# A change to a kernel

A Trainium2 kernel in Tile. Each change is traced through the code before it is run; then its result is given, and at the end why.

## The kernel

This version passes the check below. Parts that the changes do not touch are left out, as marked.

~~~python
from contextlib import ExitStack
import concourse.bass as bass
import concourse.tile as tile
from concourse import mybir
from concourse.bass import ds, ts
from concourse.masks import make_identity
from concourse._compat import with_exitstack
F32 = mybir.dt.float32
I32 = mybir.dt.int32
AF = mybir.ActivationFunctionType
ALU = mybir.AluOpType
AX = mybir.AxisListType
P = 128
EPS = 1e-5
ORDER = (1, 5, 2, 6, 7, 3, 4)
NBIG = 32
RECIPROCALS_MIN, RECIPROCALS_MAX = 1e-20, 1e20
PARAMS = ["gn_w0", "gn_b0", "bq0", "bk0", "bv0", "bp0", "gn_w1", "gn_b1", "bq1", "bk1", "bv1", "bp1"]
@with_exitstack
def two_attention_blocks_kernel(
    ctx: ExitStack,
    tc: tile.TileContext,
# ... lines 23 to 27 left out
):
    nc = tc.nc
    B, C, T = x.shape
    KC = C // P
    HT = T // 2
    NS = T // P
    const = ctx.enter_context(tc.tile_pool(name="const", bufs=1))
    small = ctx.enter_context(tc.tile_pool(name="small", bufs=3))
    par = const.tile([P, 4 * len(PARAMS)], F32, name="par")
    nc.scalar.dma_start(par, params)
    gm = const.tile([P, 2, P], F32, name="gm")
    nc.scalar.dma_start(gm, gmat.rearrange("l p m -> p l m"))
    ident = const.tile([P, P], F32, name="ident")
    make_identity(nc, ident)
    ones = const.tile([P, P], F32, name="ones")
    nc.vector.memset(ones, 1.0)
    mhalf = const.tile([P, KC], F32, name="mhalf")
    nc.vector.memset(mhalf, -0.5)
    low_recs = const.tile([P, 2, P], F32, name="low_recs")
    nc.vector.memset(low_recs, 1.0)
    all_recs = const.tile([P, 2, P], F32, name="all_recs")
    nc.gpsimd.memset(all_recs, 0.0)
    def matmul(*args, **kw):
        tc.keep_in_program_order(nc.tensor.matmul(*args, **kw))
    def transpose(*args):
        tc.keep_in_program_order(nc.tensor.transpose(*args))
    def pcols(name):
        i = 4 * PARAMS.index(name)
        return par[:, i : i + 4]
    def pcol(name, c):
        return pcols(name)[:, c : c + 1]
    ubias = const.tile([P, KC], F32, name="ubias")
    obias = [const.tile([P, KC], F32, name=f"obias{i}") for i in range(2)]
    dram = ctx.enter_context(tc.tile_pool(name="dram", bufs=1, space=bass.MemoryType.DRAM))
    products = {n: dram.tile([C, C], F32, name=f"product_{n}") for n in "mz"}
    weights = {"q": w[0], "k": w[1], "v": w[2], "p": w[3], **products}
    class GroupNorm:
        def __init__(self, layer, uid, pinned=False):
            self.layer, self.uid, self.pinned = layer, uid, pinned
            self.mv = small.tile([P, KC, 2], F32, tag="mv", name=f"mv_{uid}")
            self.st = [None] * KC
        def half_stats(self, c, half, xh):
            if self.st[c] is None:
                self.st[c] = small.tile([P, 2, 6], F32, tag="bnst", bufs=8, name=f"bnst_{self.uid}_{c}")
            stats = nc.vector.bn_stats(self.st[c][:, half, :], xh)
            if self.pinned:
                tc.keep_in_program_order(stats)
        def end_stats(self, c):
            nc.vector.bn_aggr(self.mv[:, c, :], self.st[c])
        def stats(self, c, xt):
            for i in range(2):
                self.half_stats(c, i, xt[:, ts(i, HT)])
            self.end_stats(c)
        def group_mean(self, ps):
            mean, var = self.mv[:, :, 0], self.mv[:, :, 1]
            matmul(ps, gm[:, self.layer, :], mean, start=True, stop=True)
            self.gmean = small.tile([P, KC], F32, tag="gmean", name=f"gmean_{self.uid}")
            nc.vector.tensor_copy(self.gmean, ps)
            d = small.tile([P, KC], F32, tag="d", name=f"d_{self.uid}")
            nc.vector.tensor_sub(d, mean, self.gmean)
            d2 = small.tile([P, KC], F32, tag="d2", name=f"d2_{self.uid}")
            nc.vector.tensor_mul(d2, d, d)
            self.dv = small.tile([P, KC], F32, tag="dv", name=f"dv_{self.uid}")
            nc.vector.tensor_add(self.dv, d2, var)
        def affine(self, ps):
            matmul(ps, gm[:, self.layer, :], self.dv, start=True, stop=True)
            ve = small.tile([P, KC], F32, tag="ve", name=f"ve_{self.uid}")
            nc.vector.tensor_scalar(ve, ps, EPS, None, ALU.add)
            rstd = small.tile([P, KC], F32, tag="rstd", name=f"rstd_{self.uid}")
            nc.gpsimd.tensor_tensor(rstd, ve, mhalf, ALU.pow)
            self.s = small.tile([P, KC], F32, tag="s", bufs=4, name=f"s_{self.uid}")
            nc.gpsimd.tensor_tensor(self.s, rstd, pcols(f"gn_w{self.layer}"), ALU.mult)
            ms = small.tile([P, KC], F32, tag="ms", name=f"ms_{self.uid}")
            nc.gpsimd.tensor_tensor(ms, self.gmean, self.s, ALU.mult)
            self.b = small.tile([P, KC], F32, tag="b", bufs=4, name=f"b_{self.uid}")
            nc.gpsimd.tensor_tensor(self.b, pcols(f"gn_b{self.layer}"), ms, ALU.subtract)
        def apply(self, engine, dst, src, c):
            s, b = self.s[:, c : c + 1], self.b[:, c : c + 1]
            if engine is nc.scalar:
                tc.keep_in_program_order(nc.scalar.activation(dst, src, AF.Identity, bias=b, scale=s))
            else:
                engine.tensor_scalar(dst, src, s, b, ALU.mult, ALU.add)
    def left_sums(lo, hi, s124, add, sub):
        n = len(lo)
        s1, s2, s4 = ([f(j) for j in range(n)] for f in s124)
        a11, a21, a12, a22 = [l[0] for l in lo], [l[1] for l in lo], [h[0] for h in hi], [h[1] for h in hi]
        steps = [lambda j=j: add(s1[j], a21[j], a22[j]) for j in range(n)]
        steps += [lambda j=j: sub(s2[j], s1[j], a11[j]) for j in range(n)]
        steps += [lambda j=j: sub(a21[j], a11[j], a21[j]) for j in range(n)]
        steps += [lambda j=j: sub(s4[j], a12[j], s2[j]) for j in range(n)]
        return {1: a11, 2: a12, 3: s4, 4: a22, 5: s1, 6: s2, 7: a21}, steps
    def right_sums(lo, hi, t124, sub):
        n = len(lo)
        t1, t2, t4 = ([f(j) for j in range(n)] for f in t124)
        b11, b12, b21, b22 = [l[0] for l in lo], [l[1] for l in lo], [h[0] for h in hi], [h[1] for h in hi]
        steps = [lambda j=j: sub(t1[j], b12[j], b11[j]) for j in range(n)]
        steps += [lambda j=j: sub(t2[j], b22[j], t1[j]) for j in range(n)]
        steps += [lambda j=j: sub(b12[j], b22[j], b12[j]) for j in range(n)]
        steps += [lambda j=j: sub(t4[j], b21[j], t2[j]) for j in range(n)]
        return {1: b11, 2: b21, 3: b22, 4: t4, 5: t1, 6: t2, 7: b12}, steps
    def main_path(ctx):
        big = ctx.enter_context(tc.tile_pool(name="big", bufs=NBIG))
        wpool = ctx.enter_context(tc.tile_pool(name="wpool", bufs=3))
        upool = ctx.enter_context(tc.tile_pool(name="upool", bufs=1))
        rpool = ctx.enter_context(tc.tile_pool(name="rpool", bufs=2))
        rowpool = ctx.enter_context(tc.tile_pool(name="rows", bufs=3, space=bass.MemoryType.DRAM))
        spool = ctx.enter_context(tc.tile_pool(name="spill", bufs=2, space=bass.MemoryType.DRAM))
        ps_acc = ctx.enter_context(tc.tile_pool(name="ps_acc", bufs=2, space=bass.MemoryType.PSUM))
        def big_tile(name, shape=(P, T)):
            return big.tile(list(shape), F32, tag="big", name=name)
        def pair_tile(name):
            return big_tile(name, (P, 2, HT))
        def acc_tile(name):
            return ps_acc.tile([P, HT], F32, tag="acc", name=name)
        ps_pools = []
        ps_stack = ctx.enter_context(ExitStack())
        def psum_pools(stage, bufs):
            finish()
            ps_stack.close()
            ps_pools[:] = [
                ps_stack.enter_context(
                    tc.tile_pool(name=f"ps_{stage}_{n}", bufs=bufs, space=bass.MemoryType.PSUM)
                ) for n in "abc"
            ]
        def load_x(b, c, what):
            t = big_tile(f"{what}_{b}_{c}")
            nc.sync.dma_start(t, x[b, c * P : (c + 1) * P, :])
            return t
        background = []
        def run_background(n):
            for _ in range(min(n, len(background))):
                background.pop(0)()
        tail = []
        def finish():
            while tail:
                tail.pop(0)()
        def wino(uid, mm, done, middle=(6, 2, 5, 7), hooks=(), after=(), back=2):
# ... lines 165 to 167 left out
            def u_tile(what, i):
                return upool.tile([P, HT], F32, tag=f"{what}{i}", bufs=2 if what == "t" else 1, name=f"{what}{i}_{uid}")
            def upper(t, i, what):
                t[i] = u_tile(what, i)
                nc.vector.tensor_add(t[i], ps["b", i], t1[i])
            def step(p):
                n = bank[p]
                for i in range(2):
                    start = (n, i) not in ps
                    if start:
                        ps[n, i] = ps_pools["abc".index(n)].tile([P, HT], F32, tag="ps", name=f"ps{n}{i}_{uid}")
# ... lines 179 to 182 left out
                    elif p == 2:
                        done(i, 0, 0, ps["a", i], None)
                    elif p == 6:
                        upper(u2, i, "u")
# ... lines 187 to 201 left out
        wdram = {n: dram.tile([P, 7, 2, C // 2], F32, name=f"sums_{n}") for n in weights}
        def weight_factors(t):
            return {p: t[:, ORDER.index(p), :, :] for p in range(1, 8)}
        def prepare(n):
            t = wpool.tile([P, 7, 2, C // 2], F32, tag="w", name=f"prepare_{n}")
            half = lambda kh, mh: weights[n][ts(kh, C // 2), ts(mh, C // 2)].rearrange("(k p) m -> p k m", p=P)
            f = weight_factors(t)
            for p, kh, mh in ((1, 0, 0), (7, 0, 1), (4, 1, 1), (2, 1, 0)):
                nc.sync.dma_start(f[p], half(kh, mh))
            _, steps = left_sums(
                [(f[1], f[7])], [(f[2], f[4])], (lambda j: f[5], lambda j: f[6], lambda j: f[3]),
                lambda *a: tc.keep_in_program_order(nc.vector.tensor_add(*a)),
                lambda *a: tc.keep_in_program_order(nc.vector.tensor_sub(*a)),
            )
            return t, steps
        def keep(n, t):
            nc.sync.dma_start(wdram[n], t)
        wdram2 = {n: dram.tile([P, 7, 7, P], F32, name=f"sums2_{n}") for n in "qkm"}
        def keep2(n, t):
            u = wpool.tile([P, 4, 7, P], F32, tag="w", name=f"prepare2_{n}")
            quarter = lambda k, i: t[:, :, k, ts(i, P)]
            a11, a21, a12, a22 = quarter(0, 0), quarter(0, 1), quarter(1, 0), quarter(1, 1)
            s1, s2, s3, s4 = (u[:, i, :, :] for i in range(4))
            for dst, x, y, op in (
                (s1, a21, a22, ALU.add), (s2, s1, a11, ALU.subtract), (s3, a11, a21, ALU.subtract),
                (s4, a12, s2, ALU.subtract),
            ):
                tc.keep_in_program_order(nc.gpsimd.tensor_tensor(dst, x, y, op))
            for j, f in enumerate((a11, a12, s4, a22, s1, s2, s3)):
                nc.sync.dma_start(wdram2[n][:, :, j, :], f)
# ... lines 232 to 237 left out
        def load_weight():
            if uses:
                n = uses.pop(0)
                t = wpool.tile([P, 7 * C], F32, tag="w", name=f"w_{n[0]}_{len(uses)}")
# ... lines 242 to 250 left out
        def weight_part(n):
            name, t = loaded.pop(0)
            assert name == n
            return t
        def weight(n):
            return weight_factors(weight_part(n))
        def image_factors(h, uid, sub=nc.vector.tensor_sub):
            tiles = [pair_tile(f"t{i}_{uid}") for i in (1, 2, 4)]
            halves = lambda t: (t[:, :HT], t[:, HT:])
            return right_sums(
                [halves(t) for t in h[:2]], [halves(t) for t in h[2:]],
                [lambda j, t=t: t[:, j, :] for t in tiles], sub,
            )
        def by_channel(wf, hf, uid, done, **kw):
            def mm(p, i, ps, start):
                for k in range(2):
                    matmul(ps, wf[p][:, k, ts(i, P)], hf[p][k], start=start and k == 0, stop=k == 1, skip_group_check=True)
            wino(uid, mm, done, **kw)
        def by_token(wf, hf, name, **kw):
            out = [big_tile(f"{name}_{j}", (P, 2, C)) for j in range(NS // 2)]
            def mm(p, i, ps, start):
                for jj in range(2):
                    for k in range(2):
                        matmul(
                            ps[:, ts(jj, C // 2)], hf[p][k][:, ts(2 * i + jj, P)], wf[p][:, k, :],
                            start=start and (jj, k) == (0, 0), stop=(jj, k) == (1, 1), skip_group_check=True,
                        )
            def done(i, r, c, ps, u):
                dst = out[2 * c + i][:, :, ts(r, C // 2)]
                src = ps.rearrange("p (a b) -> p a b", a=2)
                if u is None:
                    nc.scalar.copy(dst, src)
                else:
                    nc.vector.tensor_add(dst, src, u.rearrange("p (a b) -> p a b", a=2))
            wino(name, mm, done, **kw)
            return out
        def biased(out, bias):
            def done(i, r, c, ps, u):
                oc = 2 * r + i
                dst = out[oc][:, ts(c, HT)]
                if u is None:
                    nc.scalar.activation(dst, ps, AF.Identity, bias=bias[:, oc : oc + 1])
                else:
                    nc.vector.scalar_tensor_tensor(dst, ps, bias[:, oc : oc + 1], u, ALU.add, ALU.add)
            return done
        def channel_tiles(name):
            return [big_tile(f"{name}_{c}") for c in range(KC)]
        def conv(wf, hf, bias, name, **kw):
            out = channel_tiles(name)
            by_channel(wf, hf, name, biased(out, bias), **kw)
            return out
        def inner_factors(hf, uid, pin=lambda ins: ins):
            f, steps = {}, []
            for p in ORDER:
                t = big_tile(f"inner{p}_{uid}", (P, 4, 2 * P))
                t1, t2, t3, t4 = (t[:, i, :] for i in range(4))
                b11, b12, b21, b22 = (hf[p][k][:, ts(i, 2 * P)] for k in range(2) for i in range(2))
                f[p] = {1: b11, 2: b21, 3: b22, 4: t4, 5: t1, 6: t2, 7: t3}
                def make(ops=((t1, b12, b11), (t2, b22, t1), (t3, b22, b12), (t4, b21, t2))):
                    for dst, x, y in ops:
                        pin(nc.gpsimd.tensor_tensor(dst, x, y, ALU.subtract))
                steps.append(make)
            return f, steps
        def query_factors(f, uid):
            t = big_tile(f"inner_{uid}", (P, 4, 2 * P))
            s1, s2, s3, s4 = (t[:, i, :] for i in range(4))
            a11, a21, a12, a22 = (f[k][:, ts(i, 2 * P)] for k in range(2) for i in range(2))
            for dst, x, y, op in (
                (s1, a21, a22, ALU.add), (s2, s1, a11, ALU.subtract), (s3, a11, a21, ALU.subtract),
                (s4, a12, s2, ALU.subtract),
            ):
                tc.keep_in_program_order(nc.gpsimd.tensor_tensor(dst, x, y, op))
            return {1: a11, 2: a12, 3: s4, 4: a22, 5: s1, 6: s2, 7: s3}
        def inner_steps(uid, parity, k, mm, add, y, x, extra, after7, final, early=()):
            ps, tmp = {}, {}
            def bank(n):
                ps[n] = ps_pools["abc".index(n)].tile([P, 2, 2 * P], F32, tag="ps", name=f"ps{n}_{uid}")[:, :k, :]
            def keep_tmp(what, tag):
                tmp[what] = upool.tile([P, 2, 2 * P], F32, tag=f"{tag}{parity}", name=f"{what}_{uid}")[:, :k, :]
                return tmp[what]
            def put(dst, n, at):
                if x is None:
                    (d,) = dst
                    nc.scalar.copy(d, ps[n])
                else:
                    add(dst, ps[n], x(*at))
            def step(j):
                if j == 1:
                    bank("a")
                    mm(ps["a"], 1, True)
                    bank("b")
                    nc.scalar.copy(ps["b"], ps["a"])
                elif j == 6:
                    mm(ps["b"], 6, False)
                    put([keep_tmp("u2", "u")], "b", (0, 1))
                    extra(0, 1, True, False)
                elif j == 2:
                    mm(ps["a"], 2, False)
                    put(y(0, 0), "a", (0, 0))
                    extra(0, 0, True, True)
                elif j == 5:
                    bank("c")
                    mm(ps["c"], 5, True)
                    put([keep_tmp("c5", "w")], "c", (1, 1))
                    extra(1, 1, True, False)
                elif j == 7:
                    mm(ps["b"], 7, False)
                    add(y(1, 1), ps["b"], [tmp["c5"]])
                    extra(1, 1, False, True)
                elif j == 3:
                    mm(ps["c"], 3, False)
                    add(y(0, 1), ps["c"], [tmp["u2"]])
                    extra(0, 1, False, True)
                elif j == 4:
                    mm(ps["b"], 4, False)
                    put(y(1, 0), "b", (1, 0))
                    extra(1, 0, True, True)
                run_background(1)
            step(1)
            finish()
            for g in early:
                g()
            for j in (6, 2, 5, 7):
                step(j)
            for g in after7:
                g()
            tail.extend([lambda: step(3), lambda: step(4)])
            tail.extend(final)
        def conv2(n, f, bias, name, hooks=(), after=()):
            out = channel_tiles(name)
            hooks = list(hooks)
            def blocks(places, r, cc):
                if len(places) == 2 and places[0][0] == places[1][0] and places[0][1] < places[1][1]:
                    t = out[2 * places[0][0] + r].rearrange("p (c q n) -> p c q n", c=2, q=2)
                    return [t[:, :, cc, :]]
                return [
                    out[2 * i + r].rearrange("p (c q n) -> p c q n", c=2, q=2)[:, c : c + 1, cc, :] for i, c in places
                ]
            def add(dst, ps, x):
                n = max(len(dst), len(x))
                for i in range(n):
                    d = dst[i] if len(dst) == n else dst[0][:, i : i + 1, :]
                    psi = ps[:, i : i + 1, :] if n > 1 else ps
                    xi = x[i] if len(x) == n else x[0][:, i : i + 1, :]
                    if isinstance(d, tuple):
                        d, oc = d
                        nc.vector.scalar_tensor_tensor(d, psi, bias[:, oc : oc + 1], xi, ALU.add, ALU.add)
                    else:
                        nc.vector.tensor_add(d, psi, xi)
            def more(dst, x, y, r, cc):
                (d,), (x,), (y,) = (blocks([at], r, cc) for at in (dst, x, y))
                nc.gpsimd.tensor_tensor(d, x, y, ALU.add)
            def biased_half(i, c):
                if bias is not None:
                    for r in range(2):
                        oc = 2 * i + r
                        t = out[oc][:, ts(c, HT)]
                        tc.keep_in_program_order(nc.scalar.activation(t, t, AF.Identity, bias=bias[:, oc : oc + 1]))
            def pair(s, products, y, x, final):
                def written(r, cc):
                    to = blocks(y, r, cc)
                    if s < 3 or bias is None:
                        return to
                    return [(t, 2 * i + r) for t, (i, _) in zip(to, y)]
                w = weights2[s // 2][:, (0, 2, 0, 1)[s] :]
                def mm(ps, j, start):
                    for i, p in enumerate(products):
                        matmul(ps[:, i, :], w[:, i, j - 1, :], f[p][j], start=start and i == 0, stop=True, skip_group_check=True)
                def extra(r, cc, read, done):
                    if products == (7,):
                        if read:
                            more((0, 1), (0, 1), (1, 1), r, cc)
                        if done:
                            more((1, 1), (1, 0), (1, 1), r, cc)
                inner_steps(
                    f"{name}_{s}", s % 2, len(products), mm, add, written, x and (lambda *at: blocks(x, *at)),
                    extra, hooks.pop(0) if hooks else (), final,
                )
            weights2 = [weight_part((n, 0))]
            pair(0, (1, 5), [(1, 0), (1, 1)], None, [])
            pair(1, (2, 6), [(0, 0), (0, 1)], [(1, 0), (1, 0)], [load_weight, lambda: biased_half(0, 0)])
            weights2.append(weight_part((n, 1)))
# ... lines 433 to 435 left out
        def reciprocals(total, uid, across, queue=nc.sync):
# ... lines 437 to 439 left out
            rc = rpool.tile([P, 2, P], F32, tag="rc", name=f"rc_{uid}")
            nc.vector.reciprocal(rc, sums)
            nc.vector.tensor_tensor(low_recs, low_recs, rc, ALU.min)
            nc.gpsimd.tensor_tensor(all_recs, all_recs, rc, ALU.add)
            rows = rowpool.tile([2, 4, P], F32, tag="rows", name=f"rows_{uid}")
            queue.dma_start(rows.rearrange("j i n -> i j n"), rc[0:P:32, :, :])
# ... lines 446 to 450 left out
            else:
                r = rpool.tile([P, HT], F32, tag="r", name=f"r_{uid}")
# ... lines 453 to 456 left out
        def attention0(b, q, k, v, a, extra):
            n = 0
            for hp in range(KC):
                for tb in (0, 1) if hp < KC - 1 else (1, 0):
# ... lines 461 to 463 left out
                    for s in range(NS):
                        sc = ps_pools[n % 3].tile([P, 2, HT], F32, tag="sc", name=f"sc_{uid}_{s}")
                        n += 1
                        for j in range(2):
                            matmul(
                                sc[:, j, :], k[hp][ts(j, 64), ts(s, P)], q[hp][ts(j, 64), ts(tb, HT)],
                                start=True, stop=True,
                            )
                        e = pair_tile(f"e_{uid}_{s}")
                        nc.scalar.activation(e, sc, AF.Exp, scale=(C // 8) ** -0.5)
                        if s == 1:
                            nc.vector.tensor_add(total, es[0], e)
                        elif s > 1:
                            nc.vector.tensor_add(total, total, e)
                        es.append(e)
                    for f in extra.pop(0) if extra else ():
                        f()
                    av = acc_tile(f"av_{uid}")
                    for s in range(NS):
                        for j in range(2):
                            matmul(
                                av[ts(j, 64), :], v[s // 2][:, s % 2, hp * P + j * 64 : hp * P + (j + 1) * 64],
                                es[s][:, j, :], start=(s == 0), stop=(s == NS - 1),
                            )
                    for f in extra.pop(0) if extra else ():
                        f()
                    dst = a[hp][:, ts(tb, HT)]
                    nc.scalar.copy(dst, av)
                    last = (hp, tb) == (KC - 1, 0)
                    r = reciprocals(total, uid, False, nc.scalar if last else nc.sync)
                    if not last:
                        nc.gpsimd.tensor_tensor(dst, dst, r, ALU.mult)
                    else:
                        scaled = lambda dst=dst, r=r: tc.keep_in_program_order(nc.vector.tensor_mul(dst, dst, r))
            assert not extra
            return scaled
        def scores1(b, gf, hf, uid):
            e = [big_tile(f"e_{uid}_{s}") for s in range(NS)]
            total = pair_tile(f"sum_{uid}")
            flat = total.rearrange("p a b -> p (a b)")
            scale = C**-0.5
            halves = lambda t: (t[:, :HT], t[:, HT:])
            ef = {p: [] for p in range(1, 8)}
            def part(j):
                def mm(p, i, ps, start):
                    for k in range(2):
                        matmul(
                            ps, hf[p][k][:, ts(2 * j + i, P)], gf[p][k], start=start and k == 0, stop=k == 1, skip_group_check=True
                        )
                def done(i, r, c, ps, u):
                    s = 4 * c + 2 * j + i
                    dst = e[s][:, ts(r, HT)]
                    if u is None:
                        nc.scalar.activation(dst, ps, AF.Exp, scale=scale)
                    else:
                        nc.vector.tensor_add(dst, ps, u)
                        nc.scalar.activation(dst, dst, AF.Exp, scale=scale)
                    if (r, c) == (1, 0):
                        if s == 0:
                            background.append(lambda: nc.gpsimd.tensor_copy(flat, e[0]))
                        else:
                            background.append(lambda: nc.vector.tensor_add(flat, flat, e[s]))
                    elif (r, c) == (0, 1):
                        background.append(lambda: nc.vector.tensor_add(flat, flat, e[s]))
                        if i == 1:
                            t = [pair_tile(f"t{n}_{uid}_{j}") for n in (1, 2, 4)]
                            fs, steps = right_sums(
                                [halves(e[2 * j + n]) for n in range(2)], [halves(e[4 + 2 * j + n]) for n in range(2)],
                                [lambda n, t=t: t[:, n, :] for t in t], nc.vector.tensor_sub,
                            )
                            for p in fs:
                                ef[p] += fs[p]
                            background.extend(steps)
                wino(f"sc_{uid}_{j}", mm, done, middle=(6, 2, 5, 7) if j else (2, 5, 6, 7))
            for j in range(2):
                part(j)
            return total, ef
        def scores1_twice(b, f, gf, gsteps, first, uid, stats):
            scale = C**-0.5
            e = {(c, cc, r): pair_tile(f"e_{uid}_{c}{cc}{r}") for r in range(2) for c in range(2) for cc in range(2)}
            total = pair_tile(f"sum_{uid}")
            parts = [pair_tile(f"sum{r}_{uid}") for r in range(2)]
            g2 = {1: first}
            def factors(p):
                g2[p] = query_factors(gf[p], f"{p}_{uid}")
            def blocks(at, r, cc):
                return [e[at[1], cc, at[0]][:, :, ts(r, 2 * P)]]
            def add(dst, ps, x):
                nc.vector.tensor_add(dst[0], ps, x[0])
            def more(engine, dst, x, y, r, cc):
                engine.tensor_tensor(blocks(dst, r, cc)[0], blocks(x, r, cc)[0], blocks(y, r, cc)[0], ALU.add)
            def exps(r, c):
                for cc in (1, 0):
                    nc.scalar.activation(e[c, cc, r], e[c, cc, r], AF.Exp, scale=scale)
            def add_up(r, c):
                on = lambda dst, x, y: lambda: tc.keep_in_program_order(nc.gpsimd.tensor_tensor(dst, x, y, ALU.add))
                if r == c:
                    return [on(parts[r], e[c, 0, r], e[c, 1, r])]
                return [
                    *(on(parts[r], parts[r], e[c, cc, r]) for cc in range(2)),
                    on(total[:, r, :], parts[r][:, 0, :], parts[r][:, 1, :]),
                ]
            def product(s, p, y, x, before, small, after7=(), final=()):
                def mm(ps, j, start):
                    for i in range(2):
                        matmul(
                            ps[:, i, :], f[p][j][:, ts(i, P)], g2[p][j], start=start and i == 0, stop=True, skip_group_check=True
                        )
                def extra(r, cc, read, written):
                    if p == 7:
                        if read:
                            more(nc.vector if (r, cc) == (0, 1) else nc.gpsimd, (0, 1), (0, 1), (1, 1), r, cc)
                        if written:
                            more(nc.vector if (r, cc) == (1, 0) else nc.gpsimd, (1, 1), (1, 0), (1, 1), r, cc)
                inner_steps(
                    f"{uid}_{s}", s % 2, 2, mm, add, lambda *at: blocks(y, *at), x and (lambda *at: blocks(x, *at)),
                    extra, after7, final, [lambda: background.extend(small), *(lambda q=q: factors(q) for q in before)],
                )
            product(0, 1, (1, 0), None, [2], stats[:3] + gsteps[:2])
            product(1, 2, (0, 0), (1, 0), [5], gsteps[2:4], (), [lambda: exps(0, 0)])
            product(2, 5, (1, 1), None, [6, 4], gsteps[4:])
            product(3, 6, (0, 1), (1, 0), [7, 3], add_up(0, 0) + stats[3:6])
            product(4, 7, (1, 0), (0, 1), [], stats[6:7])
            product(5, 3, (0, 1), (0, 1), [], stats[7:10], [lambda: exps(1, 1)], [lambda: exps(0, 1)])
            product(
                6, 4, (1, 0), (1, 0), [], stats[10:] + add_up(1, 1) + add_up(0, 1), (),
                [lambda: exps(1, 0), lambda: background.extend(add_up(1, 0) + steps)],
            )
            t = [[pair_tile(f"t{n}_{uid}_{cc}") for cc in range(2)] for n in (1, 2, 4)]
            engines = [nc.vector] * 4 + [nc.gpsimd] * 4
            fs, steps = right_sums(
                [(e[0, cc, 0], e[0, cc, 1]) for cc in range(2)], [(e[1, cc, 0], e[1, cc, 1]) for cc in range(2)],
                [lambda cc, n=n: t[n][cc] for n in range(3)],
                lambda *a: engines.pop(0).tensor_tensor(*a, ALU.subtract),
            )
            return total, {p: [x[:, i, :] for x in fs[p] for i in range(2)] for p in fs}
        def values1(b, zf, ef, r, xt, uid, hooks):
            def mm(p, i, ps, start):
                for k in range(4):
                    matmul(
                        ps, zf[p][k // 2][:, k % 2, ts(i, P)], ef[p][k], start=start and k == 0, stop=k == 3, skip_group_check=True
                    )
            def done(i, row, c, ps, u):
                oc = 2 * row + i
                o = upool.tile([P, HT], F32, tag="o", bufs=2, name=f"o_{uid}_{oc}_{c}")
                if u is None:
                    nc.vector.tensor_mul(o, ps, r[:, c, :])
                else:
                    nc.vector.tensor_add(o, ps, u)
                    nc.vector.tensor_mul(o, o, r[:, c, :])
                xh = xt[oc][:, ts(c, HT)]
                nc.vector.scalar_tensor_tensor(xh, o, obias[1][:, oc : oc + 1], xh, ALU.add, ALU.add)
                nc.sync.dma_start(out[b, oc * P : (oc + 1) * P, ts(c, HT)], xh)
            wino(f"av_{uid}", mm, done, middle=(2, 5, 6, 7), hooks=hooks, back=4)
        def raw(n, i):
            ts_ = [pair_tile(f"raw{n}_{h}") for h in range(2)]
            for kc in range(KC):
                nc.sync.dma_start(ts_[kc // 2][:, kc % 2, :], w[i, ts(kc, P), :])
            return [ts_[kc // 2][:, kc % 2, :] for kc in range(KC)]
        def ps_tile(n, name):
            return acc_tile(name) if n == "acc" else ps_pools["abc".index(n)].tile([P, HT], F32, tag="ps", name=name)
        def spread(f, n):
            for i in range(n):
                f(i, nc.scalar.copy if i % 2 else nc.vector.tensor_copy)
        def natural(wt, nm, banks):
            ts_ = [pair_tile(f"nat{nm}_{h}") for h in range(2)]
            t = [ts_[o // 2][:, o % 2, :] for o in range(KC)]
            pt = [ps_tile(banks[o // 2], f"tr_w{nm}_{o}") for o in range(KC)]
            for kc in range(KC):
                for o in range(KC):
                    transpose(pt[o][:, ts(kc, P)], wt[kc][:, ts(o, P)], ident)
            spread(lambda o, copy: tc.keep_in_program_order(copy(t[o], pt[o])), KC)
            return t
        def product(lhs, rhs, nm, hooks=()):
            hooks = dict(hooks)
            ts_ = [pair_tile(f"prod{nm}_{h}") for h in range(2)]
            for ic in range(KC):
                ps = ps_tile("a", f"ps_w{nm}_{ic}")
                for kc in range(KC):
                    matmul(ps, lhs[kc][:, ts(ic, P)], rhs[kc], start=(kc == 0), stop=(kc == KC - 1))
                    if ic * KC + kc in hooks:
                        hooks[ic * KC + kc]()
                nc.scalar.copy(ts_[ic // 2][:, ic % 2, :], ps)
                if ic % 2:
                    nc.sync.dma_start(
                        products[nm][ts(ic // 2, C // 2), :].rearrange("(kc p) o -> p kc o", p=P), ts_[ic // 2]
                    )
        def bias_products(lhs):
            n = len(lhs)
            ps = acc_tile("ps_bias")
            for kc in range(KC):
                for i, (m, vec) in enumerate(lhs):
                    matmul(ps[32 * i : 32 * i + 1, :], pcol(vec, kc), m[kc], start=(kc == 0), stop=(kc == KC - 1))
            row = big_tile("bias_rows")
            rows = dram.tile([n, C], F32, name="bias_rows_dram")
            for i in range(n):
                nc.vector.tensor_copy(row[32 * i : 32 * i + 1, :C], ps[32 * i : 32 * i + 1, :])
            nc.sync.dma_start(rows, row[0 : 32 * n : 32, :C])
            cols = const.tile([P, n, KC], F32, name="bias_cols")
            for i in range(n):
                nc.sync.dma_start(cols[:, i, :], rows[i].rearrange("(c p) -> p c", p=P))
            return [cols[:, i, :] for i in range(n)]
        def prologue():
            raw_k = raw("k", 5)
            raw_q = raw("q", 4)
            h0 = [load_x(0, c, "h0") for c in range(KC)]
            first = {n: prepare(n) for n in "vqk"}
            wk = natural(raw_k, "k", ("a", "b"))
            wq = natural(raw_q, "q", ("c", "acc"))
            norm = GroupNorm(0, "0_0", pinned=True)
            for c in range(KC):
                norm.stats(c, h0[c])
            hf, steps = image_factors(h0, "h0_0")
            def normed():
                norm.affine(acc_tile("gvar_0_0")[:, :KC])
                for c in range(KC):
                    norm.apply(nc.scalar if c % 2 else nc.gpsimd, h0[c], h0[c], c)
            product(
                wq, wk, "m", {6: lambda: norm.group_mean(acc_tile("gmean_0_0")[:, :KC]), 9: normed},
            )
# ... lines 684 to 695 left out
            norm1 = GroupNorm(0, "0_1")
            background.extend(lambda c=c: norm1.stats(c, x1[c]) for c in range(len(x1)))
            q = conv(weight_factors(first["q"][0]), hf, pcols("bq0"), "q0_0")
            keep2("q", first["q"][0])
# ... lines 700 to 707 left out
            norm1.group_mean(acc_tile("gmean_0_1")[:, :KC])
            product(wv, raw_p, "z")
            norm1.affine(acc_tile("gvar_0_1")[:, :KC])
            bias = bias_products([(wk, "bq1"), (raw_p, "bv1"), (raw_p0, "bv0")])
# ... lines 712 to 716 left out
            later.append([
                lambda: tc.keep_in_program_order(nc.vector.tensor_copy(ubias, bias[0])),
                lambda: tc.keep_in_program_order(nc.vector.tensor_add(obias[1], bias[1], pcols("bp1"))),
                lambda: tc.keep_in_program_order(nc.vector.tensor_add(obias[0], bias[2], pcols("bp0"))),
                load_weight,
            ])
# ... lines 723 to 726 left out
        def load_again(b, c, what):
            t = big_tile(f"{what}_{b}_{c}")
            nc.sync.dma_start(t, spills[b][c])
            return t
        def all_background():
            run_background(len(background))
        def begun(load, norm, b, what):
            t = [None] * KC
            def start(c):
                t[c] = load(b, c, what)
            return (
                t, [lambda c=c: start(c) for c in range(KC)],
                [lambda c=c: norm.apply(nc.scalar, t[c], t[c], c) for c in range(KC)],
            )
        def projection(b, af, xt, hooks=()):
            norm = GroupNorm(1, f"1_{b}", pinned=b > 0)
            stats, rest = [], []
            def residual(i, r, c, ps, u):
                oc = 2 * r + i
                xh = xt[oc][:, ts(c, HT)]
                tc.keep_in_program_order(
                    nc.vector.scalar_tensor_tensor(xh, ps, obias[0][:, oc : oc + 1], xh, ALU.add, ALU.add)
                )
                if (r, c) == (1, 1):
                    rest.append(lambda: tc.keep_in_program_order(nc.vector.tensor_add(xh, xh, u)))
                elif u is not None:
                    nc.vector.tensor_add(xh, xh, u)
                stats.append(lambda: norm.half_stats(oc, c, xh))
                if c == 1 - r:
                    stats.append(lambda: norm.end_stats(oc))
            def add_rest():
                for f in rest:
                    f()
            def store():
                spills[b] = spool.tile([KC, P, T], F32, tag="spill", name=f"spill_{b}")
                for c in range(KC):
                    nc.sync.dma_start(spills[b][c], xt[c])
# ... lines 764 to 766 left out
            )
            return norm, stats
        def norm_hooks(norm, uid):
            return [
                [], [all_background], [lambda: norm.group_mean(acc_tile(f"gmean_{uid}")[:, :KC])],
                [lambda: norm.affine(acc_tile(f"gvar_{uid}")[:, :KC])],
            ]
        def values(b, hf, hooks=()):
            inner, steps = inner_factors(hf, f"h0_{b}")
            background.extend(steps)
            norm = None
            if b + 1 < B:
                norm = GroupNorm(0, f"0_{b + 1}")
                for c in range(KC):
                    background.append(lambda c=c: norm.stats(c, load_x(b + 1, c, "ahead")))
            v = by_token(weight("v"), hf, f"v0_{b}", middle=(2, 5, 6, 7), hooks=hooks, back=4, after=[load_weight])
            return v, inner, norm
        def keys_and_queries(b, f, norm, hooks):
            k = conv2("k", f, None, f"k0_{b}", hooks)
            hooks = [[all_background], [], []]
            if norm:
                hooks[1].append(lambda: norm.group_mean(acc_tile(f"gmean_0_{b + 1}")[:, :KC]))
                hooks[2].append(lambda: norm.affine(acc_tile(f"gvar_0_{b + 1}")[:, :KC]))
            q = conv2("q", f, pcols("bq0"), f"q0_{b}", hooks)
            return q, k
        def layer1_scores(b, hf, inner, hooks=()):
            if inner:
                g = conv2("m", inner, ubias, f"g1_{b}", hooks)
            else:
                after = [load_weight, lambda: background.extend(gsteps)]
                g = conv(weight("m"), hf, ubias, f"g1_{b}", middle=(2, 5, 6, 7), back=4, after=after)
            stiles = [pair_tile(f"sg{i}_{b}") for i in (1, 2, 4)]
            halves = lambda t: (t[:, :HT], t[:, HT:])
            gf, gsteps = left_sums(
                [halves(t) for t in g[:2]], [halves(t) for t in g[2:]],
                [lambda j, t=t: t[:, j, :] for t in stiles], nc.vector.tensor_add, nc.vector.tensor_sub,
            )
            return gf, gsteps
        def layer1_rest(b, hf, inner, gf, gsteps, stats, hooks, ahead):
            if inner:
                first = query_factors(gf[1], f"1_1_{b}")
                total, ef = scores1_twice(b, inner, gf, gsteps, first, f"1_{b}", stats)
            else:
                total, ef = scores1(b, gf, hf, f"1_{b}")
            state = {}
            def sums():
                state["r"] = reciprocals(total, f"1_{b}", True)
# ... lines 814 to 826 left out
        for b in range(B):
# ... lines 828 to 840 left out
            a = channel_tiles(f"a0_{b}")
            here = lambda *t: tc.keep_in_program_order(nc.vector.tensor_sub(*t))
            af, steps = image_factors(a, f"a_{b}", here)
            if b > 0:
# ... lines 845 to 858 left out
            if b > 0:
                inner, sums2 = inner_factors(hf, f"h1_{b - 1}", tc.keep_in_program_order)
                for f in sums2:
                    f()
                norm1, stats = projection(b, af, xt, [scaled, steps[7]])
                gf, gsteps = layer1_scores(b - 1, hf, inner)
                _, _, mean, affine = norm_hooks(norm1, f"1_{b}")
                if b + 1 < B:
# ... lines 867 to 869 left out
                ahead = [loads, *([f] for f in applies)]
                layer1_rest(b - 1, hf, inner, gf, gsteps, stats, [[], mean, [], affine], ahead)
                if b + 1 < B:
                    hf, steps = image_factors(h, f"h0_{b + 1}")
# ... lines 874 to 876 left out
            elif B > 1:
                v, f, norm0 = values(1, hf, [[], [], [], [], [*steps[:7], scaled, steps[7]]])
                norm1, stats = projection(0, af, xt)
                hooks = norm_hooks(norm1, "1_0")
                hooks[0].append(lambda: background.extend(stats))
                q, k = keys_and_queries(1, f, norm0, hooks)
            else:
                for f in (*steps[:7], scaled, steps[7]):
                    f()
                all_background()
                norm1, stats = projection(0, af, xt)
                finish()
                background.extend(stats)
                for f in sum(norm_hooks(norm1, "1_0"), []):
                    f()
# ... lines 892 to 895 left out
        background.extend(steps)
        gf, gsteps = layer1_scores(B - 1, hf, None)
        layer1_rest(B - 1, hf, None, gf, gsteps, [], [[]] * 4, ())
        finish()
        good = small.tile([P, 2], F32, tag="good", name="good")
        for i, (t, op, limit, within) in enumerate(
            ((low_recs, ALU.min, RECIPROCALS_MIN, ALU.is_ge), (all_recs, ALU.add, RECIPROCALS_MAX, ALU.is_le))
        ):
            extreme = small.tile([P, 1], F32, tag="extreme", name=f"extreme{i}")
            nc.vector.tensor_reduce(extreme, t, AX.XY, op)
            nc.vector.tensor_scalar(good[:, i : i + 1], extreme, limit, None, within)
        both = small.tile([P, 1], F32, tag="both", name="both")
        nc.vector.tensor_mul(both, good[:, 0:1], good[:, 1:2])
        ps = acc_tile("ps_good")
        matmul(ps[0:1, 0:1], both, ones[:, 0:1], start=True, stop=True)
        nc.vector.tensor_scalar(flag, ps[0:1, 0:1], -1.0, float(P), ALU.mult, ALU.add)
    def general_path(b, ctx):
        imgs = ctx.enter_context(tc.tile_pool(name="gimg", bufs=1))
        qkpool = ctx.enter_context(tc.tile_pool(name="gqka", bufs=1))
        work = ctx.enter_context(tc.tile_pool(name="gwork", bufs=2))
        ps_sc = ctx.enter_context(tc.tile_pool(name="gps_sc", bufs=2, space=bass.MemoryType.PSUM))
        ps_acc = ctx.enter_context(tc.tile_pool(name="gps_acc", bufs=2, space=bass.MemoryType.PSUM))
        wpool = ctx.enter_context(tc.tile_pool(name="gw", bufs=2))
        def weight(n):
            t = wpool.tile([P, KC, C], F32, tag="w", name=f"g_w_{n}")
            nc.sync.dma_start(t, weights[n].rearrange("(kc p) o -> p kc o", p=P))
            return t
        def acc_tile(name):
            return ps_acc.tile([P, HT], F32, tag="acc", name=name)
        def normed(layer, xt):
            norm = GroupNorm(layer, f"general_{layer}")
            for c in range(KC):
                norm.stats(c, xt[c])
            norm.group_mean(acc_tile(f"g_gmean_{layer}")[:, :KC])
            norm.affine(acc_tile(f"g_gvar_{layer}")[:, :KC])
            h = [imgs.tile([P, T], F32, tag=f"h{c}", name=f"g_h{layer}_{c}") for c in range(KC)]
            for c in range(KC):
                norm.apply(nc.vector, h[c], xt[c], c)
            return h
        def by_channel(wt, h, biases, name):
            t = [qkpool.tile([P, T], F32, tag=f"{name}{oc}", name=f"g_{name}_{oc}") for oc in range(KC)]
            for oc in range(KC):
                for th in range(2):
                    ps = acc_tile(f"g_ps_{name}_{oc}_{th}")
                    for kc in range(KC):
                        nc.tensor.matmul(
                            ps, wt[:, kc, ts(oc, P)], h[kc][:, ts(th, HT)], start=(kc == 0), stop=(kc == KC - 1)
                        )
                    nc.vector.tensor_scalar(t[oc][:, ts(th, HT)], ps, biases[:, oc : oc + 1], None, ALU.add)
            return t
        def by_token(wt, h, name):
            t = qkpool.tile([P, NS, C], F32, tag="v", name=f"g_{name}")
            for s in range(NS):
                ps = acc_tile(f"g_ps_{name}_{s}")
                for kc in range(KC):
                    nc.tensor.matmul(ps, h[kc][:, ts(s, P)], wt[:, kc, :], start=(kc == 0), stop=(kc == KC - 1))
                nc.vector.tensor_copy(t[:, s, :], ps)
            return t
        def softmax_transposed(score, scale, uid):
            sc = ps_sc.tile([P, T], F32, tag="sc", name=f"g_sc_{uid}")
            for sh in range(2):
                score(sc[:, ts(sh, HT)], sh)
            top = work.tile([P, 1], F32, tag="top", name=f"g_top_{uid}")
            nc.vector.tensor_reduce(top, sc, AX.X, ALU.max)
            ntop = work.tile([P, 1], F32, tag="ntop", name=f"g_ntop_{uid}")
            nc.vector.tensor_scalar(ntop, top, -scale, None, ALU.mult)
            e = work.tile([P, T], F32, tag="e", name=f"g_e_{uid}")
            rsum = work.tile([P, 1], F32, tag="rsum", name=f"g_rsum_{uid}")
            nc.scalar.activation(e, sc, AF.Exp, bias=ntop, scale=scale, accum_out=rsum)
            rinv = work.tile([P, 1], F32, tag="rinv", name=f"g_rinv_{uid}")
            nc.vector.reciprocal(rinv, rsum)
            nc.vector.tensor_scalar(e, e, rinv, None, ALU.mult)
            eT = work.tile([P, NS, P], F32, tag="eT", name=f"g_eT_{uid}")
            for g in range(NS // 4):
# ... lines 970 to 974 left out
        xt = [imgs.tile([P, T], F32, tag=f"x{c}", name=f"g_x_{c}") for c in range(KC)]
# ... lines 976 to 981 left out
        a = [qkpool.tile([P, T], F32, tag=f"a{c}", name=f"g_a_{c}") for c in range(KC)]
# ... lines 983 to 987 left out
                    def score(dst, sh, rows=rows):
                        nc.tensor.matmul(dst, q[hp][rows, ts(t, P)], k[hp][rows, ts(sh, HT)], start=True, stop=True)
# ... lines 990 to 997 left out
        for oc in range(KC):
            for th in range(2):
# ... lines 1000 to 1004 left out
                xh = xt[oc][:, ts(th, HT)]
                nc.vector.scalar_tensor_tensor(xh, ps, obias[0][:, oc : oc + 1], xh, ALU.add, ALU.add)
        h = normed(1, xt)
        g = by_channel(weight("m"), h, ubias, "q")
        z = by_token(weight("z"), h, "z1")
        for t in range(NS):
            def score(dst, sh):
                for kc in range(KC):
                    nc.tensor.matmul(
                        dst, g[kc][:, ts(t, P)], h[kc][:, ts(sh, HT)], start=(kc == 0), stop=(kc == KC - 1)
                    )
            eT = softmax_transposed(score, C**-0.5, f"1_{t}")
            for c in range(KC):
# ... lines 1018 to 1022 left out
                xq = xt[c][:, ts(t, P)]
                nc.vector.scalar_tensor_tensor(xq, ps[:, :P], obias[1][:, c : c + 1], xq, ALU.add, ALU.add)
        for c in range(KC):
            nc.sync.dma_start(out[ds(b, 1), c * P : (c + 1) * P, :].rearrange("b p t -> (b p) t"), xt[c])
    flag = const.tile([1, 1], I32, name="flag")
# ... lines 1028 to 1033 left out
def kernel(**inputs):
# ... lines 1035 to 1038 left out
    B, C, H, W = x.shape
    NH, KC = 8, C // P
# ... lines 1041 to 1061 left out
    args = [nc.dram_tensor(n, a.shape, mybir.dt.from_np(a.dtype), kind="ExternalInput").ap() for n, a in arrays.items()]
    args.append(nc.dram_tensor("out", (B, C, H * W), F32, kind="ExternalOutput").ap())
# ... lines 1064 to 1068 left out
~~~

## The check

Each version is built for the chip and then run in the instruction-level simulator with its race detector on. The run must end, and the outputs must be finite and agree with the reference within bounds. A version can fail by a data race, a semaphore race, a deadlock, NaN or inf, wrong values, a read of memory that it has not written, or a refusal by the build. The simulator fills memory that was never written with NaN and refuses most reads of bytes that still belong to an earlier tile. Tile gives a tile its slot at its first write; tiles of one tag take their slots in the order in which the code first writes them, while other ready work may be reordered; a deadlock over slots is found when the kernel is built.

## Change 1, to the kernel above

~~~diff
--- before.py
+++ after.py
@@ -550,8 +550,10 @@
                 return [e[at[1], cc, at[0]][:, :, ts(r, 2 * P)]]
             def add(dst, ps, x):
                 nc.vector.tensor_add(dst[0], ps, x[0])
-            def more(engine, dst, x, y, r, cc):
-                engine.tensor_tensor(blocks(dst, r, cc)[0], blocks(x, r, cc)[0], blocks(y, r, cc)[0], ALU.add)
+            def more(dst, x, y, r, cc):
+                tc.keep_in_program_order(
+                    nc.gpsimd.tensor_tensor(blocks(dst, r, cc)[0], blocks(x, r, cc)[0], blocks(y, r, cc)[0], ALU.add)
+                )
             def exps(r, c):
                 for cc in (1, 0):
                     nc.scalar.activation(e[c, cc, r], e[c, cc, r], AF.Exp, scale=scale)
@@ -570,23 +572,22 @@
                             ps[:, i, :], f[p][j][:, ts(i, P)], g2[p][j], start=start and i == 0, stop=True, skip_group_check=True
                         )
                 def extra(r, cc, read, written):
-                    if p == 7:
-                        if read:
-                            more(nc.vector if (r, cc) == (0, 1) else nc.gpsimd, (0, 1), (0, 1), (1, 1), r, cc)
-                        if written:
-                            more(nc.vector if (r, cc) == (1, 0) else nc.gpsimd, (1, 1), (1, 0), (1, 1), r, cc)
+                    if p == 6 and written:
+                        more((0, 1), (1, 0), (1, 1), r, cc)
+                    if p == 7 and written:
+                        more((1, 1), (1, 0), (1, 1), r, cc)
                 inner_steps(
                     f"{uid}_{s}", s % 2, 2, mm, add, lambda *at: blocks(y, *at), x and (lambda *at: blocks(x, *at)),
                     extra, after7, final, [lambda: background.extend(small), *(lambda q=q: factors(q) for q in before)],
                 )
             product(0, 1, (1, 0), None, [2], stats[:3] + gsteps[:2])
             product(1, 2, (0, 0), (1, 0), [5], gsteps[2:4], (), [lambda: exps(0, 0)])
-            product(2, 5, (1, 1), None, [6, 4], gsteps[4:])
-            product(3, 6, (0, 1), (1, 0), [7, 3], add_up(0, 0) + stats[3:6])
-            product(4, 7, (1, 0), (0, 1), [], stats[6:7])
-            product(5, 3, (0, 1), (0, 1), [], stats[7:10], [lambda: exps(1, 1)], [lambda: exps(0, 1)])
+            product(2, 5, (1, 1), None, [6, 4, 7, 3], gsteps[4:] + stats[3:6])
+            product(3, 6, (1, 0), (1, 0), [], stats[6:7])
+            product(4, 7, (1, 0), (1, 0), [], stats[7:9])
+            product(5, 3, (0, 1), (0, 1), [], stats[9:11] + add_up(0, 0), [lambda: exps(1, 1)], [lambda: exps(0, 1)])
             product(
-                6, 4, (1, 0), (1, 0), [], stats[10:] + add_up(1, 1) + add_up(0, 1), (),
+                6, 4, (1, 0), (1, 0), [], stats[11:] + add_up(1, 1) + add_up(0, 1), (),
                 [lambda: exps(1, 0), lambda: background.extend(add_up(1, 0) + steps)],
             )
             t = [[pair_tile(f"t{n}_{uid}_{cc}") for cc in range(2)] for n in (1, 2, 4)]
~~~

### Trace

1. Hunks in the diff's order.
 - `more` in `scores1_twice` loses its `engine` argument. Every call becomes `nc.gpsimd.tensor_tensor(...)` under `tc.keep_in_program_order`, on `e` tiles of tag "big".
 - `extra` no longer acts on `read`. For p == 6 it writes place (0,1) from (1,0) and (1,1). For p == 7 it writes (1,1) from (1,0) and (1,1).
 - `product(2, 5, ...)` gets `before` = [6, 4, 7, 3] instead of [6, 4], and `small` = `gsteps[4:] + stats[3:6]`.
 - `product(3, 6, ...)` now has y = x = (1,0), no `before`, and `stats[6:7]`.
 - `product(4, 7, ...)` has y = x = (1,0) and `stats[7:9]`.
 - `product(5, ...)` takes `stats[9:11] + add_up(0, 0)`; `product(6, ...)` takes `stats[11:]`.
 No PSUM pool or shape changes. The "big" tag sees some first writes move.

2. The operand rule for `more`: `nc.gpsimd.tensor_tensor(blocks(...)...)` touches only `e` tiles, made by `pair_tile` in SBUF. GpSimd is barred from PSUM, and these operands are not in it. The two inputs and the output all have shape [P, 2, 2P]. Closed.

3. Is the algebra of the new places still right? Write Mp for outer product p.
 - Product 0 puts M1 in (1,0); product 1 puts M2 + M1 in (0,0); product 2 puts M5 in (1,1).
 - New product 3 puts M6 + M1 = U2 in (1,0), and `more((0, 1), (1, 0), (1, 1), r, cc)` puts U2 + M5 = U4 in (0,1).
 - Product 4 makes (1,0) = U2 + M7 = U3, then `more((1, 1), (1, 0), (1, 1), ...)` makes (1,1) = U3 + M5.
 - Product 5 adds M3 to (0,1); product 6 adds M4 to (1,0).
 These are the same four sums as in the old version, so the algebra holds.

4. Does working in place at (1,0) read a block after it is overwritten? Inside `inner_steps` each block has its own read and write.
 - Block (0,1) is read at j = 6 into `u2` and written at j = 3.
 - Block (0,0) is read and written by one `add` at j = 2, elementwise over identical patterns.
 - Block (1,1) is read at j = 5 into `c5` and written at j = 7.
 - Block (1,0) is read and written at j = 4.
 Each read precedes or coincides with its write. In every case `extra(..., True)` for `written` follows the write in the same step. Does the M5 block exist when product 3's `more` reads it? Product 2's tail (j = 3, 4) runs in product 3's `finish()`, right after `step(1)`, and the first `more` comes later at j = 2. That ordering holds.

5. The moved `before` list. `product` passes this early list: `[lambda: background.extend(small), *(lambda q=q: factors(q) for q in before)]`. `inner_steps` runs it with `for g in early: g()`, after `step(1)` and `finish()` and before `for j in (6, 2, 5, 7): step(j)`. For product 2 the calls are, in order: `background.extend(gsteps[4:] + stats[3:6])`, `factors(6)`, `factors(4)`, `factors(7)`, `factors(3)`. Extending the list runs nothing. Entries are popped only by `run_background`, called at the end of each `step`. `query_factors` contains no such call. So no entry of `gsteps[4:]` can have been traced when `factors(7)` and `factors(3)` are traced.

6. What is in `gsteps[4:]`? `layer1_scores` builds `gf, gsteps = left_sums(...)` with n = 2, which gives eight steps:
 - 0 and 1: `add(s1[j], a21[j], a22[j])`
 - 2 and 3: `sub(s2[j], s1[j], a11[j])`
 - 4 and 5: `sub(a21[j], a11[j], a21[j])`
 - 6 and 7: `sub(s4[j], a12[j], s2[j])`
 The returned map has 3: s4, 7: a21 (to become S3 in place), 5: s1, 6: s2 and 4: a22. Therefore `gf[7]` is correct only after steps 4 and 5, and `gf[3]` is written only by steps 6 and 7.

7. Were the earlier factors safe by this accounting? `factors(5)` in product 1 needs steps 0 and 1, queued in product 0. `factors(6)` in product 2 needs steps 2 and 3, queued in product 1. `factors(4)` needs only a22, part of g itself. Do the queued steps pop in time? Product 0's pops at j = 6, 2, 5, 7 give four, then the tail steps and `step(1)` of the next product give three more before that product's early list. That is seven pops for five entries `stats[:3] + gsteps[:2]`, if nothing older is queued. In the old version `factors(7)` and `factors(3)` stood in product 3, seven pops after the four `gsteps[4:]` entries were queued. The new call sits zero pops after.

8. Could another line run `gsteps[4:]` earlier? With `inner` present, `layer1_scores` takes `g = conv2(...)` and does not queue `gsteps`; only the other branch does. `layer1_rest` hands `gsteps` straight to `scores1_twice`. Lines 867 to 869, between `layer1_scores` and `layer1_rest`, belong to the test `if b + 1 < B` and likely only set `h`, `loads` and `applies`, so the printed lines likely decide there. This path is used whenever b > 0 in the loop; the batch size itself is in unprinted lines, but the change has effect only there.

9. Follow `factors(7)`: `query_factors(gf[7], ...)` reads a21 as g left it, before step 4 overwrites it. The bytes are written, so the result is finite, but it belongs to A21 rather than S3 = A11 - A21. M7 would be wrong.

10. Follow `factors(3)`: `query_factors(gf[3], ...)` executes `nc.gpsimd.tensor_tensor(s1, a21, a22, ALU.add)`, where a21 = `f[0][:, 256:512]` and a22 = `f[1][:, 256:512]`. Here `f[0]` and `f[1]` are `t[:, 0, :]` and `t[:, 1, :]` of the tile `sg4_{b}`. That tile has had no write: its only writers are steps 6 and 7, still in `background`. Tile makes dependencies from the code's order, so the later writes become writes-after-read and cannot feed this read. The tile has no slot at that point either, since a slot comes with the first write. This is a read of a tile that no earlier code has written, on every schedule.

11. Remaining places, briefly. `add_up(0, 0)` moves to product 5. It reads the exponentials of (0,0), which `exps(0, 0)` in product 1's final list issues in product 2's `finish()`. It writes `parts[0]` before `add_up(0, 1)` in product 6 accumulates on it, so that order holds. With `stats[:3]` in product 0, the `stats` slices 3:6, 6:7, 7:9, 9:11 and 11: cover the list once. Four query tiles now take "big" slots before (0,1) is first written, which raises pressure on the 32 slots; the total depends on partly unprinted lines.

12. Weighing. The premature `factors(7)` would give wrong values, and slot pressure is only possible trouble. The premature `factors(3)` reads a tile with no earlier write and is certain, and it is met before any output exists. The forecast is a failure by reading unwritten memory, whether reported at the build or by the simulator.

Verdict before the run: it reads memory that it has not written, or goes out of bounds (chance of passing: 3 in 100).

### Result

The version deadlocked.

~~~text
DeadlockException: Deadlock detected!
Tile w_k_53_3364 (needed by I-3365, InstDMACopy from kernel.py::246) is waiting for a slot of tag 'w' of pool 'wpool' (bufs=3); all of that tag's slots are held by w_k_54_2938, w_v_55_2853, w_z_56_2791.
Tile e_1_0_111_2921 (needed by I-3051, InstTensorTensor from kernel.py::552) is waiting for a slot of tag 'big' of pool 'big' (bufs=32); all of that tag's slots are held by e_1_0_000_2914, e_1_0_001_2918, e_1_0_010_2915, e_1_0_011_2919, e_1_0_101_2920, g1_0_0_2766, g1_0_1_2767, g1_0_2_2768, g1_0_3_2769, h1_0_0_1958, h1_0_1_1960, h1_0_2_1962, h1_0_3_1964, inner3_h1_0_2689, inner4_h1_0_2690, inner5_h1_0_2685, inner6_h1_0_2687, inner7_h1_0_2688, inner_3_1_0_3029, inner_4_1_0_3019, inner_6_1_0_3014, inner_7_1_0_3024, sg1_0_2906, sg2_0_2907, sg4_0_2908, t1_h1_0_1973, t2_h1_0_1974, t4_h1_0_1975, x_1 [cut]
If the tiles on a line above must be live at the same time, raise bufs= for their tag or give some of them another tag.
  line 1065, in kernel: with tile.TileContext(nc) as tc:
~~~

## Trying a fix

The `big` line names 28 holders before its cut: five `e`, four `g1`, four `h1`, five `inner…_h1_0`, four query tiles, three `sg`, three `t…_h1_0`; likely four `x_1` tiles fill 32. `e_1_0_111_2921` is first written at product 2's j = 7. The list [6, 4, 7, 3] puts four query tiles ahead of it. `t1_h1_0`, `sg1_0` and `inner5_h1_0` go only after j = 4, whose matmul waits for that `add` to read bank b. The `w` line is likely a consequence. Step 10's unwritten read is a second fault of the same line. The repair must delay `factors(7)` and `factors(3)` past product 2 and `gsteps[4:]`; product 3's early list does both and keeps the in-place sums.

~~~diff
--- before.py
+++ after.py
@@ -583,6 +583,6 @@
             product(0, 1, (1, 0), None, [2], stats[:3] + gsteps[:2])
             product(1, 2, (0, 0), (1, 0), [5], gsteps[2:4], (), [lambda: exps(0, 0)])
-            product(2, 5, (1, 1), None, [6, 4, 7, 3], gsteps[4:] + stats[3:6])
-            product(3, 6, (1, 0), (1, 0), [], stats[6:7])
+            product(2, 5, (1, 1), None, [6, 4], gsteps[4:] + stats[3:6])
+            product(3, 6, (1, 0), (1, 0), [7, 3], stats[6:7])
             product(4, 7, (1, 0), (1, 0), [], stats[7:9])
             product(5, 3, (0, 1), (0, 1), [], stats[9:11] + add_up(0, 0), [lambda: exps(1, 1)], [lambda: exps(0, 1)])
~~~

Two query tiles fewer leave 30 slots held where `e_1_0_111` asks. After product 2 its three operand tiles go, so product 3 reaches about 30 before `(0, 1)` takes two more, exactly 32 by this count. Seven pops trace `gsteps[4:]` before the moved factors, which cures the unwritten read. The remaining risks are the tight count and the newly pinned GpSimd order, with left-out lines able to shift either; a pass is likely. Chance of passing: 85 in 100.

The patched version passed the check.

The run confirms that the two moved calls end the build's deadlock, with the patched version passing the check but not run on a chip. It cures that fault and the unwritten read, though no run tested the latter alone. It gives up only the early building of the last two query tiles. The first cause errs on `t1_h1_0`: `f[p] = {1: b11, 2: b21, 3: b22, 4: t4` makes j = 3 its last use in product 2, and that matmul goes to bank c and does not wait for the blocked `add`. The message still lists the tile, so a later use, likely in left-out lines, holds it. It need not go after product 2, and the forecast's "three operand tiles go" and "exactly 32" are unproven. The `x_1` count and the `w` reading were guesses resting on left-out lines.

## Why change 1 failed

The rule that decides the case is the check's: tiles of one tag are first written in code order, so a tile moved forward takes its slot before a later one whose write lets others go. Before the change, `[7, 3]` stood in product 3, behind both first writes at (1,1). That place also protected the read of `gf[3]`: a tile must have been written by earlier code, and `gsteps[4:]` had been popped by then.

On a chip. The build stops while the instructions are being ordered, so no program exists and nothing reaches a chip.

The trace in hindsight. Step 11 went wrong. It noted that "Four query tiles now take "big" slots before (0,1) is first written" but named the wrong block. In the old version all four query tiles also came before (0,1) was first written, so the change added nothing there. The block that mattered was (1,1), first written in product 2 itself, half of it at j = 7. The step then left the sum open as partly unprinted. The printed first writes and `NBIG = 32` allowed a rough count at that write, though some lifetimes lie in unprinted lines. Step 12 accordingly ranked slot pressure as only possible.

The read in steps 5, 6, 8 and 10 is sound by the code: `factors(3)` precedes every queued `gsteps[4:]` entry. No run reported it. `inner_3_1_0` holds a slot, so its first write was ordered and the unwritten read did not stop the ordering. The patched version lacks this fault: seven pops separate the queueing from `factors(7)`. "Met before any output exists" ignored that a slot deadlock ends the build first.

To carry over. When a change moves first writes of a shared tag ahead of another first write of that tag, count the live tiles against `bufs` at each later first write. Check whether the tiles holding slots can be released only after that very write.
